# A change to a kernel

A Trainium2 kernel in raw Bass. Each change is traced through the code before it is run; then its result is given, and at the end why.

## The inputs

From the reference program:

~~~python
kernel_name = 'mk_perceiver_d4_seqx_r8_6fdcb4'
~~~

The reference program's inputs, by name, type and shape:

~~~text
x: float32 [16, 64, 128]
ctx_1024: float32 [16, 1601, 128]
mask_BxS2_bf1: bool [16, 1601]
L0_attn_w_qkv: float32 [128, 384]
L0_attn_b_qkv: float32 [384]
L0_attn_w_out: float32 [128, 128]
L0_attn_b_out: float32 [128]
L0_ffn_w_gate: float32 [352, 128]
L0_ffn_w_up: float32 [352, 128]
L0_ffn_w_down: float32 [128, 352]
L1_xattn_Wq: float32 [128, 1024]
L1_xattn_Wk: float32 [128, 1024]
L1_xattn_Wv: float32 [128, 1024]
L1_xattn_Wo: float32 [1024, 128]
L1_xattn_bo: float32 [128]
L1_attn_Wk: float32 [128, 128]
L1_attn_bk: float32 [128]
L1_attn_Wv: float32 [128, 512]
L1_attn_bv: float32 [512]
L1_attn_Wf: float32 [512, 128]
L1_attn_bf: float32 [128]
L1_ffn_gate_w: float32 [8, 128]
L1_ffn_fc1_w: float32 [8, 512, 128]
L1_ffn_fc1_b: float32 [8, 1, 512]
L1_ffn_fc2_w: float32 [8, 512, 128]
L1_ffn_fc2_b: float32 [8, 1, 128]
L2_xattn_w_q: float32 [128, 1024]
L2_xattn_w_k: float32 [128, 1024]
L2_xattn_w_v: float32 [128, 1024]
L2_xattn_w_o: float32 [1024, 128]
L2_attn_weight: float32 [2048, 128]
L2_ffn_w_router: float32 [8, 128]
L2_ffn_b_router: float32 [8]
L2_ffn_w_experts: float32 [8, 128, 128]
L2_ffn_b_experts: float32 [8, 128]
L3_xattn_Wq: float32 [128, 128]
L3_xattn_bq: float32 [128]
L3_xattn_Wk: float32 [128, 128]
L3_xattn_bk: float32 [128]
L3_xattn_Wv: float32 [128, 128]
L3_xattn_bv: float32 [128]
L3_xattn_Wo: float32 [128, 128]
L3_xattn_bo: float32 [128]
L3_attn_w_qkv: float32 [3072, 128]
L3_attn_w_out: float32 [128, 1024]
L3_attn_b_out: float32 [128]
L3_ffn_router_w: float32 [128, 8]
L3_ffn_w1: float32 [8, 128, 128]
L3_ffn_w2: float32 [8, 128, 128]
L3_ffn_shared_gate_up: float32 [128, 256]
L3_ffn_shared_down: float32 [128, 128]
L3_ffn_shared_gate_w: float32 [128, 1]
~~~

## The kernel

This version passes the check below. Parts that the changes do not touch are left out, as marked.

~~~python
from contextlib import ExitStack
import concourse.bass as bass
from concourse import mybir
ALU = mybir.AluOpType
ACT = mybir.ActivationFunctionType
F32 = mybir.dt.float32
F32R = mybir.dt.float32r
I32 = mybir.dt.int32
U8 = mybir.dt.uint8
X = mybir.AxisListType.X
ds = bass.ds
B, S, D = 16, 64, 128
NT = B * S // 128
K = 1601
KC = [(c * 128, min(128, K - c * 128)) for c in range((K + 127) // 128)]
KB = [(c * 512, min(512, K - c * 512)) for c in range((K + 511) // 512)]
H = 16
E = 8
NEG = -1.0e30
LN_EPS = 1e-5
HIGH = -4096
ONE = 1
# ... lines 23 to 26 left out
    def __init__(self, eng, sem, base=0):
        self.eng, self.sem, self.base, self.n = eng, sem, base, 0
# ... lines 29 to 44 left out
        self.xnT = self.keep("xnT", [128, NT * 128])
        self.ident = self.keep("ident", [128, 128])
        self.ones = self.keep("ones", [128, 128])
        self.headmask = self.keep("headmask", [128, H])
        self.bias_row = self.keep("bias_row", [128, D])
# ... lines 50 to 53 left out
    def sem(self, name):
        self.used += 1
        return self.pool[self.used - 1]
    def credit(self, sems):
        for sem in sems:
# ... lines 59 to 63 left out
        for sem in used:
            self.nc.gpsimd.sem_clear(sem)
        self.credit(used)
    def sb(self, st, name, shape, dt=F32):
        self.n += 1
        return st.enter_context(self.nc.sbuf_tensor(f"{name}_{self.n}", shape, dt))
    def ps(self, st, name, shape, dt=F32):
        self.n += 1
        return st.enter_context(self.nc.psum_tensor(f"{name}_{self.n}", shape, dt))
def row_bcast(vec, n=128):
    return vec.rearrange("(a d) -> a d", a=1).to_broadcast([n, vec.shape[0]])
def bc(ap, shape):
    return ap.to_broadcast(shape)
# ... lines 77 to 81 left out
        def _(sp):
            sp.dma_start(c.x[:], c.dram["x"].rearrange("(t b) s d -> (b s) t d", b=2)).then_inc(loaded, 16)
            sp.wait_ge(loaded, 16 + ONE)
# ... lines 85 to 99 left out
def layernorm(c, loads=(), fills=(), late_loads=()):
    nc = c.nc
    HALF = NT // 2
# ... lines 103 to 110 left out
        turned, done = c.sem("xn_turned"), c.sem("xnT_done")
# ... lines 112 to 125 left out
            def _(pool):
                for out, value in fills:
                    pool.memset(out, value).then_inc(filled, 1)
                if fills:
                    pool.wait_ge(filled, len(fills) + ONE)
# ... lines 131 to 137 left out
                def invert(h):
                    dve.wait_ge(std_ready, h + 1 + ONE)
                    part = slice(h * HALF, h * HALF + HALF)
                    dve.reciprocal(inv[:, part], std[:, part]).then_inc(inv_ready, 1)
                def normalise(t):
                    dve.wait_ge(inv_ready, t // HALF + 1 + ONE)
                    dve.tensor_scalar(c.xn[:, t, :], c.x[:, t, :], moments[:, t, 0:1], inv[:, t:t + 1],
                                      ALU.subtract, ALU.mult).then_inc(xn_ready, 1)
# ... lines 146 to 169 left out
            def _(pe):
                for t in range(NT):
                    pe.wait_ge(xn_ready, t + 1 + ONE)
                    pe.transpose(pt[:, t, :], c.xn[:, t, :], c.ident[:]).then_inc(turned, 1)
# ... lines 174 to 177 left out
        turned, copied = c.sem("turned"), c.sem("turn_copied")
        with nc.Block() as block:
            @block.tensor
            def _(pe):
                for n, (out, src) in enumerate(jobs):
                    if n >= 2:
                        pe.wait_ge(copied, n - 1 + ONE)
                    p, f = src.shape
                    pe.transpose(pt[n % 2][0:f, 0:p], src, c.ident[0:p, 0:p]).then_inc(turned, 1)
            @block.vector
            def _(dve):
                for n, (out, src) in enumerate(jobs):
                    p, f = src.shape
                    dve.wait_ge(turned, n + 1 + ONE)
                    dve.tensor_copy(out, pt[n % 2][0:f, 0:p]).then_inc(copied, 1)
                dve.wait_ge(copied, len(jobs) + ONE)
# ... lines 194 to 210 left out
            def _(dve):
                for n, (out, terms) in enumerate(jobs):
                    p, f = out.shape
                    dve.wait_ge(summed, n + 1 + ONE)
                    dve.tensor_copy(out, pm[n % 2][0:p, 0:f]).then_inc(copied, 1)
                dve.wait_ge(copied, len(jobs) + ONE)
# ... lines 217 to 222 left out
        def _(dve):
            for h in range(H):
                dve.tensor_scalar(spread[:, h, :], rhs, c.headmask[:, h:h + 1], None, ALU.mult
                                  ).then_inc(spread_done, 1)
            dve.wait_ge(spread_done, H + ONE)
# ... lines 228 to 318 left out
            def _(act):
                for n in range(1, JOBS, 2):
                    act.wait_ge(made, n + 1 + ONE)
                    act.activation(target(n), bank(n), ACT.Copy,
                                   scale=scale if TURNS <= n < TURNS + 4 else 1.0).then_inc(by_act, 1)
                act.wait_ge(by_act, JOBS // 2 + ONE)
def wide_cross_attention(c, wq, wk, wv, wo, bo, scale, masked):
    nc = c.nc
    NC = len(KC)
    UNITS = 2 * B
    W = H // 2 * S
# ... lines 330 to 335 left out
    with ExitStack() as st:
        M = c.sb(st, "M", [128, H, D])
# ... lines 338 to 350 left out
        li = c.sb(st, "li", [128, 4])
# ... lines 352 to 378 left out
        psT = c.ps(st, "psT", [128, 512])
        psB = c.ps(st, "psB", [128, 512])
        psA = c.ps(st, "psA", [128, 512])
        psY = c.ps(st, "psY", [128, 512])
# ... lines 383 to 388 left out
        acc_turned, max_ready, max_spread = c.sem("acc_turned"), c.sem("max_ready"), c.sem("max_spread")
        shifted, exp_done, used = c.sem("shifted"), c.sem("exp_done"), c.sem("used")
        li_ready, u_ready, u_turned, ut_ready = c.sem("li_ready"), c.sem("u_ready"), c.sem("u_turned"), c.sem("ut_ready")
        y_ready, y_added, x_done = c.sem("y_ready"), c.sem("y_added"), c.sem("x_done")
# ... lines 393 to 395 left out
        def keys(k):
            return KC[k][1]
# ... lines 398 to 479 left out
                def sums(p):
                    pe.wait_ge(ut_ready, 4 * p + 4 + ONE)
                    pe.wait_ge(stat_high, 4 * min(p + 3, NT) + ONE)
                    for h in range(H):
                        last = pe.matmul(psY[:, 0:D], UT[:, h, :, :], N[:, h, :], start=(h == 0), stop=(h == H - 1))
                    last.then_inc(y_ready, 1)
# ... lines 486 to 525 left out
                def exps(u, k):
                    i, n = NC * u + k, keys(k)
                    act.wait_ge(shifted, i + 1 + ONE)
                    act.activation(ST[0:n, i % SLOTS, :], ST[0:n, i % SLOTS, :], ACT.Exp).then_inc(exp_done, 1)
# ... lines 530 to 669 left out
def topk_cross_attention(c, N, QT, WkT, bk):
    nc = c.nc
    NC = len(KC)
    TB = H // 2
    T = B * TB
    HALF = (K + 1) // 2
# ... lines 676 to 687 left out
        P = c.sb(st, "P", [128, 2, K])
        PT = c.sb(st, "PT", [128, 2, NC, 128])
# ... lines 690 to 698 left out
        li = c.sb(st, "li", [128, 2])
        ones = c.sb(st, "ones", [128, 1])
# ... lines 701 to 703 left out
        psT = c.ps(st, "psT", [128, 2, 512])
# ... lines 705 to 718 left out
        folded, listed, max_ready = c.sem("folded"), c.sem("listed"), c.sem("max_ready")
# ... lines 720 to 723 left out
        p_ready, turned, pt_ready = c.sem("p_ready"), c.sem("turned"), c.sem("pt_ready")
        u_ready, li_ready, us_ready = c.sem("u_ready"), c.sem("li_ready"), c.sem("us_ready")
        u_turned, ut_ready = c.sem("u_turned"), c.sem("ut_ready")
        y_ready, y_added = c.sem("y_ready"), c.sem("y_added")
# ... lines 728 to 819 left out
                def sums(p):
                    pe.wait_ge(ut_ready, 2 * TB * (p + 1) + ONE)
                    for h in range(H):
                        last = pe.matmul(psZ[:, 128:256], UT[:, h, :, :], N[:, h, :], start=(h == 0),
                                         stop=(h == H - 1))
                    last.then_inc(y_ready, 1)
# ... lines 826 to 869 left out
                def exps(t):
                    act.wait_ge(max_ready, t + 1 + ONE)
                    if t >= 2:
                        act.wait_ge(p_ready, t - 1 + ONE)
                    act.activation(EX[:, t % 2, :], SS[:, t % 3, 0:K], ACT.Exp, bias=mneg[:, t % 2:t % 2 + 1]
                                   ).then_inc(exp_done, 1)
# ... lines 876 to 1031 left out
                def add(p):
                    dve.wait_ge(y_ready, p + 1 + ONE)
                    dve.tensor_tensor(c.x[:, p, :], c.x[:, p, :], psZ[:, 128:256], ALU.add).then_inc(y_added, 1)
# ... lines 1035 to 1062 left out
def stage_l3_xattn(c):
    nc, d = c.nc, c.dram
    with ExitStack() as st:
# ... lines 1066 to 1068 left out
        bias = c.sb(st, "biases", [128, 3])
        with ExitStack() as s2:
            W = c.sb(s2, "W", [128, 4, D])
            WvN = c.sb(s2, "WvN", [128, D])
            bo = c.sb(s2, "bo", [128, D])
# ... lines 1074 to 1084 left out
def spread_bias(c, col, w, bo):
    nc = c.nc
    with ExitStack() as st:
        cols = c.sb(st, "bias_cols", [128, 128])
        pb = c.ps(st, "bias_ps", [128, D])
        made, summed, done = c.sem("cols_made"), c.sem("bias_summed"), c.sem("bias_done")
        with nc.Block() as block:
            @block.vector
            def _(dve):
                dve.tensor_scalar(cols[:], c.ones[:], col, None, ALU.mult).then_inc(made, 1)
                dve.wait_ge(summed, 1 + ONE)
                if bo is None:
                    dve.tensor_copy(c.bias_row[:], pb[:]).then_inc(done, 1)
                else:
                    dve.tensor_tensor(c.bias_row[:], pb[:], bo[:], ALU.add).then_inc(done, 1)
                dve.wait_ge(done, 1 + ONE)
            @block.tensor
            def _(pe):
                pe.wait_ge(made, 1 + ONE)
                pe.matmul(pb[:], cols[:], w, start=True, stop=True).then_inc(summed, 1)
def project(c, out, w, src, bias, scale):
    nc = c.nc
    with ExitStack() as st:
        pp = c.ps(st, "proj", [128, B * S])
        summed, done = c.sem("proj_summed"), c.sem("proj_done")
        with nc.Block() as block:
            @block.tensor
            def _(pe):
                for n in range(0, B * S, 512):
                    pe.matmul(pp[:, n:n + 512], w, src[:, n:n + 512], start=True, stop=True).then_inc(summed, 1)
            @block.vector
            def _(dve):
# ... lines 1117 to 1119 left out
                else:
                    dve.tensor_scalar(out[:], pp[:], bias, scale, ALU.add, ALU.mult).then_inc(done, 1)
                dve.wait_ge(done, 1 + ONE)
def attention_masks(c, st, kind):
    nc = c.nc
    mask = c.sb(st, "mask", [128, 1, S])
# ... lines 1126 to 1128 left out
    with nc.Block() as block:
        if kind == "h":
            @block.vector
            def _(dve):
                odd = c.ident[:].rearrange("p (b h a e) -> p b h a e", b=2, h=2, e=2)
                link = Link(dve, flagged)
                for b in range(2):
                    link(dve.reduce_sum(halves[:, b:b + 1], odd[:, b, 1, :, 1], axis=X))
                link(dve.tensor_tensor(flag[:], halves[:, 0:1], halves[:, 1:2], ALU.add))
        @block.gpsimd
        def _(pool):
            link = Link(pool, order)
            link(pool.memset(mask[:], 0.0))
            for b in range(2):
                m = mask[b * S:b * S + S, 0, :]
                link(pool.affine_select(out=m, in_=m, compare_op=ALU.is_ge, fill=NEG, base=0,
                                        pattern=[[-1, S]], channel_multiplier=1))
                if kind == "h":
                    for k in range(0, S, 16):
                        mk = mask[b * S:b * S + S, 0, k:k + 16]
                        link(pool.affine_select(out=mk, in_=mk, compare_op=ALU.is_ge, fill=NEG, base=k + 15,
                                                pattern=[[0, 16]], channel_multiplier=-1))
    return mask, flag
LINKS_SA = {"l0": 10, "l1": 7, "l2": 5, "h": 16}
def small_attention(c, kind, W, Wq=None, bq=None, Wk=None, bk=None, M=None, scale=1.0, bv_row=None, Wf=None):
    nc = c.nc
    V = 32 if kind == "l1" else D
    LANES = range(2)
    NI = NT // 2
    with ExitStack() as st:
# ... lines 1159 to 1162 left out
        mask, flag = attention_masks(c, st, kind) if kind != "l2" else (None, None)
        xs, qT, kT = lanes("xs", [128, 128]), lanes("qT", [128, 128]), lanes("kT", [128, 128])
        Kb = lanes("Kb", [128, 2, H, S]) if kind != "h" else None
        Sm, Pn, PT = lanes("Sm", [128, H, S]), lanes("Pn", [128, H, S]), lanes("PT", [128, 8, 128])
        mx, sm = lanes("mx", [128, H, 1]), lanes("sm", [128, H, 1])
        VW = lanes("VW", [128, 2, 8, 2 if kind == "l1" else 1, V])
        if kind == "l0":
            Ksq, qsq, qm2 = lanes("Ksq", [128, 2, H, S]), lanes("qsq", [128, 128]), lanes("qm2", [128, 128])
            hmx = c.sb(st, "hmx", [128, H, S])
        if kind == "l1":
            G, GT = lanes("G", [128, 512]), lanes("GT", [128, 4, 128])
# ... lines 1174 to 1181 left out
        kb_ready, ksq_ready, s_ready = signals("kb_ready"), signals("ksq_ready"), signals("s_ready")
        sq_ready, w_free, sub_ready, e_ready = (signals(n) for n in ("sq_ready", "w_free", "sub_ready", "e_ready"))
        pn_ready, v_ready, vw_ready = signals("pn_ready"), signals("v_ready"), signals("vw_ready")
        turned, pt_ready, o_ready = signals("turned"), signals("pt_ready"), signals("o_ready")
        o_added, g_ready, g_turned = signals("o_added"), signals("g_ready"), signals("g_turned")
        gt_ready, y_ready, x_done = signals("gt_ready"), signals("y_ready"), signals("x_done")
# ... lines 1188 to 1201 left out
        with nc.Block() as block:
            @block.vector
            def _(dve):
                def tokens(i, l, link):
                    dve.tensor_copy(xs[l][:], c.xnT[:, ds(i * 256 + l * 128, 128)]).then_inc(xs_ready[l], 1)
                def operands(i, l, link):
# ... lines 1208 to 1210 left out
                    if kind in ("l0", "l1"):
# ... lines 1212 to 1218 left out
                        dve.tensor_scalar(k, psW[l][:, 512:640], bk, None, ALU.add).then_inc(qk_ready[l], 1)
# ... lines 1220 to 1264 left out
                def weigh(i, l, link):
                    e, m = Pn[l], sm[l]
                    dve.wait_ge(e_ready[l], i * (2 if kind == "h" else 1) + (2 if kind == "h" else 1) + ONE)
# ... lines 1268 to 1278 left out
                    dve.tensor_tensor(e[:], e[:], bc(m[:], [128, H, S]), ALU.mult).then_inc(pn_ready[l], 1)
                def add_bias(i, l, link):
                    dve.wait_ge(o_ready[l], i + 1 + ONE)
                    dve.tensor_tensor(G[l][:], psS[l][:, 0, :], bv_row, ALU.add).then_inc(o_added[l], 1)
                def add(i, l, link):
                    xt = c.x[:, ds(i * 2 + l, 1), :].rearrange("p a d -> p (a d)")
                    if kind == "l1":
                        dve.wait_ge(y_ready[l], i + 1 + ONE)
# ... lines 1287 to 1289 left out
                    else:
                        dve.wait_ge(o_ready[l], i + 1 + ONE)
                        link(dve.tensor_tensor(xt, xt, psS[l][:, 0, 0:128], ALU.add))
                    dve.tensor_tensor(xt, xt, c.bias_row[:], ALU.add).then_inc(x_done[l], 1)
# ... lines 1294 to 1308 left out
            def _(pool):
                if kind == "h":
                    return
                with pool.Fori(0, NI) as i:
                    for l in LANES:
                        pool.wait_ge(qk_ready[l], i + 1 + ONE)
                        for b in range(2):
                            pool.tensor_tensor(
# ... lines 1317 to 1319 left out
                                ).then_inc(kb_ready[l], 1)
            @block.scalar
            def _(act):
                def key_squares(i, l):
                    act.wait_ge(kb_ready[l], i * 2 + 2 + ONE)
                    act.activation(Ksq[l][:], Kb[l][:], ACT.Square).then_inc(ksq_ready[l], 1)
                def dot_squares(i, l):
                    act.wait_ge(s_ready[l], i + 1 + ONE)
                    act.activation(Pn[l][:].rearrange("p h k -> p (h k)"), psS[l][:].rearrange("p a b -> p (a b)"),
                                   ACT.Square).then_inc(sq_ready[l], 1)
                def values(i, l, b):
                    act.wait_ge(v_ready[l], i * 2 + (b + 1) + ONE)
# ... lines 1332 to 1339 left out
                def exps(i, l):
                    if kind == "h":
                        act.wait_ge(sub_ready[l], i * 2 + 1 + ONE)
                        act.activation(A1[l][:], A1[l][:], ACT.Exp).then_inc(e_ready[l], 1)
# ... lines 1344 to 1346 left out
                    act.activation(Pn[l][:], Sm[l][:], ACT.Exp).then_inc(e_ready[l], 1)
                def weights(i, l):
                    act.wait_ge(turned[l], i + 1 + ONE)
                    act.activation(PT[l][:].rearrange("p a t -> p (a t)"), psW[l][:], ACT.Copy
                                   ).then_inc(pt_ready[l], 1)
                def gelu(i, l):
                    act.wait_ge(o_added[l], i + 1 + ONE)
                    act.activation(G[l][:], G[l][:], ACT.Gelu).then_inc(g_ready[l], 1)
# ... lines 1355 to 1367 left out
            def _(pe):
                def project(i, l):
                    pe.wait_ge(xs_ready[l], i + 1 + ONE)
                    if kind == "l0":
                        pe.matmul(psW[l][:, 0:128], Wq, xs[l][:], start=True, stop=True)
                    if kind in ("l0", "l1"):
                        pe.matmul(psW[l][:, 512:640], Wk, xs[l][:], start=True, stop=True).then_inc(proj_ready[l], 1)
# ... lines 1375 to 1381 left out
                def scores(i, l):
                    pe.wait_ge(qk_ready[l], i + 1 + ONE)
                    if kind != "h":
                        pe.wait_ge(kb_ready[l], i * 2 + 2 + ONE)
                    if kind == "l0":
                        pe.wait_ge(ksq_ready[l], i + 1 + ONE)
                    pe.wait_ge(x_done[l], i + ONE)
                    for b in range(2):
# ... lines 1390 to 1398 left out
                        for n in range(2):
                            hs = slice(8 * n, 8 * n + 8)
                            last = pe.matmul(psS[l][r, n, :], qT[l][:, r], Kb[l][:, b, hs, :], start=True, stop=True)
                            if kind == "l0":
                                far = psW[l][r, n * 512:n * 512 + 512]
# ... lines 1404 to 1407 left out
                def values(i, l, b):
                    if kind == "l0":
# ... lines 1410 to 1413 left out
                    for e in range(2):
                        for n in range(0, 8 * V, 512):
                            w = min(512, 8 * V)
                            hs = slice(n // V, (n + w) // V)
                            last = pe.matmul(psW[l][e * 64:e * 64 + 64, n:n + w],
                                             xs[l][:, b * S:b * S + S], W2[:, e, hs, :], start=True, stop=True)
                    last.then_inc(v_ready[l], 1)
                def turn(i, l):
                    pe.wait_ge(pn_ready[l], i + 1 + ONE)
                    pe.wait_ge(vw_ready[l], i * 2 + 2 + ONE)
                    for a in range(8):
                        last = pe.transpose(psW[l][:, a * 128:a * 128 + 128],
                                            Pn[l][:, 2 * a:2 * a + 2, :].rearrange("p h k -> p (h k)"), c.ident[:])
                    last.then_inc(turned[l], 1)
                def sums(i, l):
                    pe.wait_ge(pt_ready[l], i + 1 + ONE)
                    for b in range(2):
                        r = slice(b * S, b * S + S)
                        for a in range(8):
                            if kind == "l1":
                                last = pe.matmul(psS[l][r, 0, a * 64:a * 64 + 64], PT[l][:, a, r],
                                                 VW[l][:, b, a].rearrange("p c v -> p (c v)"), start=True, stop=True)
                            else:
                                last = pe.matmul(psS[l][r, 0, 0:128], PT[l][:, a, r], VW[l][:, b, a, 0, :],
                                                 start=(a == 0), stop=(a == 7))
                    last.then_inc(o_ready[l], 1)
                def turn_gelu(i, l):
                    pe.wait_ge(g_ready[l], i + 1 + ONE)
                    for a in range(4):
                        last = pe.transpose(psW[l][:, a * 128:a * 128 + 128], G[l][:, a * 128:a * 128 + 128],
                                            c.ident[:])
                    last.then_inc(g_turned[l], 1)
                def output(i, l):
                    pe.wait_ge(gt_ready[l], i + 1 + ONE)
                    for a in range(4):
                        last = pe.matmul(psS[l][:, 1, 0:128], GT[l][:, a, :], Wf[:, a, :],
                                         start=(a == 0), stop=(a == 3))
                    last.then_inc(y_ready[l], 1)
                steps = [project]
                steps += [lambda i, l, n=n: project_heads(i, l, n) for n in range(2)] if kind == "h" else []
                steps += [scores]
                steps += [lambda i, l, b=b: values(i, l, b) for b in range(2)]
                steps += [turn, sums]
                steps += [turn_gelu, output] if kind == "l1" else []
                with pe.Fori(0, NI) as i:
# ... lines 1459 to 1482 stand in the diff
        W = c.sb(st, "W", [128, H, 32])
        Wk = c.sb(st, "Wk", [128, D])
        bk = c.sb(st, "bk", [128, 1])
        bv = c.sb(st, "bv", [128, 512])
        Wf = c.sb(st, "Wf", [128, 4, D])
        layernorm(c, [(W[:].rearrange("p h v -> p (h v)"), d["L1_attn_Wv"]), (Wk[:], d["L1_attn_Wk"]),
                     (bk[:], d["L1_attn_bk"].rearrange("(p a) -> p a", a=1)), (bv[:], row_bcast(d["L1_attn_bv"])),
                     (Wf[:], d["L1_attn_Wf"].rearrange("(a p) d -> p a d", p=128)),
                     (c.bias_row[:], row_bcast(d["L1_attn_bf"]))])
        small_attention(c, "l1", W[:], Wk=Wk[:], bk=bk[:], bv_row=bv[:], Wf=Wf)
def stage_l2_attn(c):
    d = c.dram
    with ExitStack() as st:
        W = c.sb(st, "W", [128, H, D])
        layernorm(c, [(W[:], d["L2_attn_weight"].rearrange("(h p) d -> p h d", p=128))], [(c.bias_row[:], 0.0)])
        small_attention(c, "l2", W[:], scale=8.0 ** -0.5)
def stage_l3_attn(c):
    d = c.dram
    with ExitStack() as st:
        M = c.sb(st, "M", [128, H, D])
        W = c.sb(st, "W", [128, H, D])
        with ExitStack() as s2:
            w = c.sb(s2, "w", [128, 3, 8, D])
            wo = c.sb(s2, "wo", [128, 8, 128])
            woT = c.sb(s2, "woT", [128, 8, 128])
            layernorm(c, [(w[:].rearrange("p q a d -> p (q a) d"),
                          d["L3_attn_w_qkv"].rearrange("(a p) d -> p a d", p=128)),
                         (wo[:].rearrange("p a b -> p (a b)"), d["L3_attn_w_out"]),
                         (c.bias_row[:], row_bcast(d["L3_attn_b_out"]))])
            turn_all(c, [(woT[:, a, :], wo[:, a, :]) for a in range(8)])
            def half(t, h):
                return t[(h % 2) * 64:(h % 2) * 64 + 64, h // 2, :]
            multiply_all(c, [(M[:, h, :], [(half(w[:, 0], h), half(w[:, 1], h))]) for h in range(H)]
                         + [(W[:, h, :], [(half(w[:, 2], h), half(woT, h))]) for h in range(H)])
        small_attention(c, "h", W[:], M=M, scale=0.125)
def route(c, st, Wr, br, weights, cap=None):
    nc = c.nc
    coef = c.sb(st, "coef", [128, NT, E])
    with ExitStack() as s:
        p = c.sb(s, "p", [128, NT, E])
        rest = c.sb(s, "rest", [128, NT, E])
        first = c.sb(s, "first", [128, 2, NT, E])
        rank = c.sb(s, "rank", [128, NT, E])
        m = c.sb(s, "m", [128, 2, NT, 1])
# ... lines 1527 to 1529 left out
        ps = c.ps(s, "logits", [128, NT * E])
# ... lines 1531 to 1533 left out
        with nc.Block() as block:
            @block.gpsimd
            def _(pool):
# ... lines 1537 to 1540 left out
                link(pool.affine_select(out=tri[:], in_=tri[:], compare_op=ALU.is_ge, fill=0.0, base=0,
                                        pattern=[[1, 128]], channel_multiplier=-1))
# ... lines 1543 to 1557 left out
            def _(act):
                act.wait_ge(sub, 1 + ONE)
                act.activation(p[:], p[:], ACT.Exp).then_inc(expd, 1)
            @block.vector
            def _(dve):
# ... lines 1563 to 1568 left out
                dve.tensor_tensor(p[:], p[:], bc(r[:], [128, NT, E]), ALU.subtract).then_inc(sub, 1)
# ... lines 1570 to 1615 left out
            def _(pe):
                for t in range(NT):
                    last = pe.matmul(pb[:, t, :], cT[:, t, :], b, start=True, stop=True)
                last.then_inc(summed, 1)
            @block.vector
            def _(dve):
                dve.wait_ge(summed, 1 + ONE)
                dve.tensor_tensor(c.x[:], c.x[:], pb[:], ALU.add).then_inc(added, 1)
                dve.wait_ge(added, 1 + ONE)
def experts(c, coef, w1, w2, C, func, b1=None):
    nc = c.nc
    turn = b1 is not None
    with ExitStack() as st:
# ... lines 1629 to 1635 left out
        psY = c.ps(st, "psY", [128, 2, 512])
# ... lines 1637 to 1639 left out
        h_ready, h_done, y_ready, y_used = (c.sem(n) for n in ("h_ready", "h_done", "y_ready", "y_used"))
        with nc.Block() as block:
# ... lines 1642 to 1647 left out
            def _(sp):
                load(sp, 0, 0)
                load(sp, 1, 1)
                with sp.Fori(0, E // 2 - 1) as i:
                    for j in range(2):
                        sp.wait_ge(y_ready, i * 4 + (2 * j + 2) + ONE)
# ... lines 1654 to 1656 left out
            def _(pe):
                with pe.Fori(0, E // 2) as i:
                    def up(k):
                        j, half = k // 2, k % 2
# ... lines 1661 to 1671 left out
                    def down(k):
# ... lines 1673 to 1680 left out
                        last.then_inc(y_ready, 1)
# ... lines 1682 to 1687 left out
            def _(act):
                with act.Fori(0, E // 2) as i:
                    for k in range(4):
# ... lines 1691 to 1693 left out
                        act.wait_ge(y_ready, i * 4 + (k - 1 if k else 0) + ONE)
                        for q in range(C):
                            act.wait_ge(h_ready, (i * 4 + k) * C + (q + 1) + ONE)
                            act.activation(hT[:, k % 2, q, :], psH[:, q, :], func,
                                           bias=be[:, j, q:q + 1] if turn else 0.0).then_inc(h_done, 1)
            @block.vector
            def _(dve):
                with dve.Fori(0, E // 2) as i:
# ... lines 1702 to 1712 left out
                    def add(k):
                        j, half = k // 2, k % 2
                        dve.wait_ge(coef_ready, i * 2 + (j + 1) + ONE)
                        dve.wait_ge(y_used, i * 4 + k + ONE)
                        dve.wait_ge(y_ready, i * 4 + (k + 1) + ONE)
# ... lines 1718 to 1759 left out
        ps = c.ps(st, "psE", [128, 2, E * D])
# ... lines 1761 to 1781 left out
def stage_l3_ffn(c):
    nc, d = c.nc, c.dram
    with ExitStack() as st:
# ... lines 1785 to 1797 left out
        psY = c.ps(st, "psY", [128, NT, D])
# ... lines 1799 to 1814 left out
            def _(act):
                act.wait_ge(made, 1 + ONE)
                act.activation(gate[:], psG[:], ACT.Silu).then_inc(gated, 1)
                act.activation(sg[:], psg[:], ACT.Sigmoid).then_inc(gated, 1)
# ... lines 1819 to 1834 left out
    link(dve.scalar_tensor_tensor(out=a, in0=v, scalar=-1.0, in1=v, op0=ALU.mult, op1=ALU.max))
    link(dve.tensor_scalar(q, a, 5.0, 2.0, ALU.is_gt, ALU.mult))
    for mid in (3.5, 2.5):
        link(dve.scalar_tensor_tensor(out=q, in0=a, scalar=mid, in1=q, op0=ALU.is_gt, op1=ALU.add))
    link(dve.tensor_scalar(q, q, 2.0, None, ALU.mult))
    for mid in (1.75, 1.25, 0.75, 0.25):
        link(dve.scalar_tensor_tensor(out=q, in0=a, scalar=mid, in1=q, op0=ALU.is_gt, op1=ALU.add))
# ... lines 1842 to 1846 left out
    I = 352
# ... lines 1848 to 1868 left out
                def _(dve):
                    link = Link(dve, order)
                    for v in parts:
                        p, n = v.shape[0], v.shape[1]
                        quantize(dve, link, v, a[0:p, 0:n, :], q[0:p, 0:n, :], s[0:p, 0:n, :], r[0:p, 0:n, :])
# ... lines 1874 to 1892 left out
                def _(act):
                    for t in range(NT):
                        act.wait_ge(made, t + 1 + ONE)
                        act.activation(u[:, t, :], pg[:, t % 2, 0:I], ACT.Silu).then_inc(silu, 1)
                @block.vector
                def _(dve):
                    for t in range(NT):
                        dve.wait_ge(silu, t + 1 + ONE)
                        dve.tensor_tensor(h[:, t, :], u[:, t, :], pu[:, t % 2, 0:I], ALU.mult).then_inc(used, 1)
                    dve.wait_ge(used, NT + ONE)
        quantize_all([h[:].rearrange("p t (n b) -> p (t n) b", b=16)])
        turn_all(c, [(hT[0:n, k, t, :], h[:, t, o:o + n]) for k, (o, n) in enumerate(IC) for t in range(NT)])
        py = c.ps(st, "py", [128, NT, D])
# ... lines 1906 to 1908 left out
            def _(pe):
                for t in range(NT):
                    for k, (o, n) in enumerate(IC):
                        last = pe.matmul(py[:, t, :], hT[0:n, k, t, :], wdT[0:n, k, :], start=(k == 0), stop=(k == 2))
                last.then_inc(summed, 1)
            @block.vector
            def _(dve):
                dve.wait_ge(summed, 1 + ONE)
                dve.tensor_tensor(c.x[:], c.x[:], py[:], ALU.add).then_inc(added, 1)
                dve.wait_ge(added, 1 + ONE)
# ... lines 1919 to 1925 left out
def distances(c, dist):
    nc = c.nc
    NATS, TURNS = 3, 4
    with ExitStack() as st:
# ... lines 1930 to 1943 left out
        psD = c.ps(st, "psD", [128, 4, 512])
# ... lines 1945 to 1947 left out
        turned, copied, squared = c.sem("turned"), c.sem("copied"), c.sem("squared")
        halved, own_squares, own_norms = c.sem("xm2_ready"), c.sem("own_squares"), c.sem("own_norms")
        made, clamped, rooted = c.sem("made"), c.sem("clamped"), c.sem("rooted")
        with nc.Block() as block:
# ... lines 1952 to 1971 left out
            def _(pe):
                def turn(b):
# ... lines 1974 to 2057 left out
ROWS = (K + BLOCKS - 1) // BLOCKS
FROM = [(r * ROWS, min(ROWS, K - r * ROWS)) for r in range(BLOCKS)]
CG = 16
def by_block(pool, link, tile, values):
    link(pool.memset(tile, values[-1]))
    for r in range(BLOCKS - 1, 0, -1):
        link(pool.affine_select(out=tile, in_=tile, compare_op=ALU.is_ge, fill=values[r - 1], base=-r * B,
                                pattern=[[0, 1]], channel_multiplier=1))
# ... lines 2066 to 2068 left out
    G = 4
# ... lines 2070 to 2081 left out
            rows = c.sb(s2, "rows", [128, 2, G + 1, ROWS + 1])
# ... lines 2083 to 2270 left out
        part = c.sb(st, "part", [128, 1])
# ... lines 2272 to 2287 left out
                def _(pool):
                    link = Link(pool, rows_made)
                    link(pool.iota(row[:], pattern=[[128, len(KC)]], base=1, channel_multiplier=1,
                                   allow_small_or_imprecise_dtypes=True))
                    link(pool.tensor_scalar(row_next[:], row[:], 1.0, None, ALU.add))
# ... lines 2293 to 2301 left out
                def _(act):
                    for n in range(S):
                        act.wait_ge(placed, n + 1 + ONE)
                        act.activation(taken[:, S - 1 - n:S - n], ps_taken[n % 4][:], ACT.Copy).then_inc(kept, 1)
# ... lines 2306 to 2326 left out
        after = c.sb(st, "after", [128, 2, 256])
# ... lines 2328 to 2369 left out
                def add(half):
                    t = slice(half * 4, half * 4 + 4)
                    dve.wait_ge(summed_up, 8 * half + 8 + ONE)
                    dve.tensor_tensor(c.x[:, t, :], c.x[:, t, :], psX[:, t, :], ALU.add).then_inc(added, 1)
# ... lines 2374 to 2399 left out
            def _(sp):
                sp.dma_start(out.rearrange("(t b) s d -> (b s) t d", b=2), c.x[:]).then_inc(stored, 16)
                sp.wait_ge(stored, 16 + ONE)
# ... lines 2403 to 2418 left out
~~~

## The check

Each version is built for the chip and then run in the instruction-level simulator with its race detector on. The run must end, and the outputs must be finite and agree with the reference within bounds. A version can fail by a data race, a semaphore race, a deadlock, NaN or inf, wrong values, a read of memory that it has not written, or a refusal by the build. The simulator fills memory that was never written with NaN and refuses most reads of bytes that still belong to an earlier tile. The race detector takes semaphore waits and drains, with what follows from them, as order. Queue order serves between TensorE's matmuls and transposes, except in the row-tile case below; on another engine it does not order a compute instruction's write after an earlier compute instruction's read, whatever the distance. It also counts as data races, when nothing orders them, two engines on one PSUM bank and 32-partition quadrant, reads included; two matmuls from different row tiles of one tiling mode into one bank and quadrant; and two Pool instructions in which different Q7 cores both read or both write the same 16 partitions, the cores being counted from each operand's start partition. A wait on an engine's compute instruction covers its earlier compute instructions. Most reads of SBUF or PSUM bytes last written under another tensor's name are refused, padding included.

## Change 1, to the kernel above

~~~diff
--- before.py
+++ after.py
@@ -1459,24 +1459,318 @@
                     for step in steps:
                         for l in LANES:
                             step(i, l)
+def attention_distance_scores(c, Wqkv, bias, Wo):
+    nc = c.nc
+    EPS = 1e-6
+    G = 8
+    HALF = B * S // 2
+    Wq, Wk, Wv = Wqkv[:, 0, :], Wqkv[:, 1, :], Wqkv[:, 2, :]
+    with ExitStack() as st:
+        qT = c.sb(st, "qT", [128, B * S])
+        qm2 = c.sb(st, "qm2", [128, B * S])
+        qsq = c.sb(st, "qsq", [128, B * S])
+        kT = c.sb(st, "kT", [128, B * S])
+        mask = c.sb(st, "mask", [128, 1, S])
+        group_mask = c.sb(st, "group_mask", [128, G, 1])
+        group_rows = c.sb(st, "group_rows", [128, G, S])
+        Kb = c.sb(st, "Kb", [128, 2, 2, G, S])
+        Ksq = c.sb(st, "Ksq", [128, 2, 2, G, S])
+        V = c.sb(st, "V", [128, B, 8, 2, 9])
+        R = c.sb(st, "R", [128, 2, H, S])
+        P = c.sb(st, "P", [128, 3, H, S])
+        mx = c.sb(st, "mx", [128, 2, H])
+        nmx = c.sb(st, "nmx", [128, 2, H])
+        PT = c.sb(st, "PT", [128, 2, 8, 128])
+        li = c.sb(st, "li", [128, H, 1])
+        O = c.sb(st, "O", [128, 2, H, 8])
+        OT = c.sb(st, "OT", [128, 2, 128])
+        psF = c.ps(st, "psF", [128, 2, 2, 512])
+        psD = c.ps(st, "psD", [128, 2, 512])
+        psT = c.ps(st, "psT", [128, 4, 128])
+        psM = c.ps(st, "psM", [128, 512])
+        psO = psM[:, 0:144].rearrange("p (h v) -> p h v", v=9)
+        psOT, psY = psM[:, 144:272], psM[:, 272:400]
+        q_made, k_made, v_made = c.sem("q_made"), c.sem("k_made"), c.sem("v_made")
+        q_ready, qsq_raw, q_forms = c.sem("q_ready"), c.sem("qsq_raw"), c.sem("q_forms")
+        k_ready, v_ready, v_filled = c.sem("k_ready"), c.sem("v_ready"), c.sem("v_filled")
+        pool_order, mask_ready, biased = c.sem("pool_order"), c.sem("mask_ready"), c.sem("x_biased")
+        kb_ready, ksq_ready, dots_ready, far_ready = (c.sem(n) for n in ("kb_ready", "ksq_ready", "dots_ready", "far_ready"))
+        squared, inverted, mixed, masked = (c.sem(n) for n in ("squared", "inverted", "mixed", "masked"))
+        max_found, max_ready, e_ready = c.sem("max_found"), c.sem("max_ready"), c.sem("e_ready")
+        turned, pt_ready, o_ready = c.sem("turned"), c.sem("pt_ready"), c.sem("o_ready")
+        li_ready, o_normed, o_turned = c.sem("li_ready"), c.sem("o_normed"), c.sem("o_turned")
+        ot_ready, y_ready, y_added = c.sem("ot_ready"), c.sem("y_ready"), c.sem("y_added")
+        def rows(n):
+            return slice(n * S, n * S + S)
+        with nc.Block() as block:
+            @block.gpsimd
+            def _(pool):
+                def keys(t):
+                    pool.wait_ge(k_ready, t // 4 + 1 + ONE)
+                    if t == 0:
+                        pool.wait_ge(mask_ready, 1 + ONE)
+                    if t >= 2:
+                        pool.wait_ge(far_ready, t - 1 + ONE)
+                        pool.wait_ge(dots_ready, t - 1 + ONE)
+                    for b in range(2):
+                        own = kT[:, t * 128 + b * S:t * 128 + b * S + S].rearrange("p (a s) -> p a s", a=1)
+                        pool.tensor_tensor(Kb[:, t % 2, b], bc(own, [128, G, S]), bc(group_mask[:], [128, G, S]),
+                                           ALU.mult).then_inc(kb_ready, 1)
+                def mix(t):
+                    p = P[:, t % 3]
+                    pool.wait_ge(squared, t + 1 + ONE)
+                    pool.wait_ge(inverted, t + 1 + ONE)
+                    pool.tensor_tensor(p, p, R[:, t % 2], ALU.mult).then_inc(mixed, 1)
+                    pool.wait_ge(mixed, t + 1 + ONE)
+                    pool.tensor_tensor(p, p, bc(mask[:], [128, H, S]), ALU.add).then_inc(masked, 1)
+                pool.tensor_tensor(group_mask[:, :, 0], c.headmask[:, 0:G], c.headmask[:, G:H], ALU.add
+                                   ).then_inc(mask_ready, 1)
+                link = Link(pool, pool_order)
+                link(pool.memset(mask[:], 0.0))
+                for b in range(2):
+                    m = mask[rows(b), 0, :]
+                    link(pool.affine_select(out=m, in_=m, compare_op=ALU.is_ge, fill=NEG, base=0, pattern=[[-1, S]],
+                                            channel_multiplier=1))
+                keys(0)
+                pool.memset(V[:], 0.0).then_inc(v_filled, 1)
+                pool.wait_ge(v_filled, 1 + ONE)
+                for e in range(2):
+                    pool.memset(V[rows(e), :, :, e, 8:9], 1.0).then_inc(v_filled, 1)
+                pool.wait_ge(v_filled, 3 + ONE)
+                keys(1)
+                pool.tensor_tensor(c.x[:], c.x[:], bc(c.bias_row[:].rearrange("p (a d) -> p a d", a=1), [128, NT, D]),
+                                   ALU.add).then_inc(biased, 1)
+                for t in range(NT):
+                    mix(t)
+                    if t + 2 < NT:
+                        keys(t + 2)
+            @block.tensor
+            def _(pe):
+                def project(n):
+                    cols = slice(n * HALF, n * HALF + HALF)
+                    pe.matmul(psF[:, 1, n, :], Wk, c.xnT[:, cols], start=True, stop=True).then_inc(k_made, 1)
+                    pe.matmul(psF[:, 0, n, :], Wq, c.xnT[:, cols], start=True, stop=True).then_inc(q_made, 1)
+                def values(p):
+                    out = psM if p % 2 == 0 else psT[:].rearrange("p a t -> p (a t)")
+                    if p >= 2:
+                        pe.wait_ge(v_ready, 2 * (p - 1) + ONE)
+                    for n in range(4):
+                        own = c.xnT[:, (4 * p + n) * S:(4 * p + n) * S + S]
+                        for e in range(2):
+                            last = pe.matmul(out[rows(e), n * 128:n * 128 + 128], own, Wv, start=True, stop=True)
+                    last.then_inc(v_made, 1)
+                def dots(t):
+                    pe.wait_ge(kb_ready, 2 * t + 2 + ONE)
+                    pe.wait_ge(q_ready, 2 + ONE)
+                    if t:
+                        pe.wait_ge(squared, t + ONE)
+                    for b in range(2):
+                        own = slice(t * 128 + b * S, t * 128 + b * S + S)
+                        for g in range(2):
+                            last = pe.matmul(psD[rows(b), g, :], qT[rows(g), own], Kb[rows(g), t % 2, b], start=True,
+                                             stop=True)
+                    last.then_inc(dots_ready, 1)
+                def far(t, part):
+                    if part == 0:
+                        pe.wait_ge(q_forms, 5 + ONE)
+                        if t == 0:
+                            pe.wait_ge(k_ready, 2 + ONE)
+                            pe.wait_ge(qsq_raw, 2 + ONE)
+                        if t >= 2:
+                            pe.wait_ge(inverted, t - 1 + ONE)
+                    if part == 2:
+                        pe.wait_ge(ksq_ready, t + 1 + ONE)
+                    for b in range(2):
+                        own = slice(t * 128 + b * S, t * 128 + b * S + S)
+                        for g in range(2):
+                            q, k = [(qsq[rows(g), own], group_rows[rows(g)]), (qm2[rows(g), own], Kb[rows(g), t % 2, b]),
+                                    (c.ones[rows(g), 0:S], Ksq[rows(g), t % 2, b])][part]
+                            last = pe.matmul(psF[rows(b), t % 2, g, :], q, k, start=(part == 0), stop=(part == 2))
+                    if part == 2:
+                        last.then_inc(far_ready, 1)
+                def turn(t, half):
+                    pe.wait_ge(e_ready, 2 * t + half + 1 + ONE)
+                    if t == 0 and half == 0:
+                        pe.wait_ge(v_ready, 8 + ONE)
+                    elif t or half:
+                        pe.wait_ge(pt_ready, 2 * t + half + ONE)
+                    for a in range(4):
+                        h = 8 * half + 2 * a
+                        last = pe.transpose(psT[:, a, :], P[:, t % 3, h:h + 2, :].rearrange("p h k -> p (h k)"), c.ident[:])
+                    last.then_inc(turned, 1)
+                def sums(t):
+                    pe.wait_ge(pt_ready, 2 * t + 2 + ONE)
+                    for a in range(8):
+                        for b in range(2):
+                            last = pe.matmul(psO[rows(b), 2 * a:2 * a + 2, :], PT[:, t % 2, a, rows(b)],
+                                             V[:, 2 * t + b, a, :, :], start=True, stop=True)
+                    last.then_inc(o_ready, 1)
+                def turn_sums(t):
+                    pe.wait_ge(o_normed, t + 1 + ONE)
+                    pe.transpose(psOT, O[:, t % 2].rearrange("p h v -> p (h v)"), c.ident[:]).then_inc(o_turned, 1)
+                def output(t):
+                    pe.wait_ge(ot_ready, t + 1 + ONE)
+                    pe.matmul(psY, OT[:, t % 2, :], Wo, start=True, stop=True).then_inc(y_ready, 1)
+                for n in range(2):
+                    project(n)
+                values(0)
+                values(1)
+                dots(0)
+                for part in range(3):
+                    far(0, part)
+                values(2)
+                values(3)
+                for i in range(NT + 4):
+                    if i == 2:
+                        pe.wait_ge(v_ready, 8 + ONE)
+                    if 0 <= i - 3 < NT:
+                        if i >= 5:
+                            pe.wait_ge(y_added, i - 4 + ONE)
+                        if i == 4:
+                            pe.wait_ge(ot_ready, 1 + ONE)
+                        turn_sums(i - 3)
+                    if 0 <= i - 4 < NT:
+                        output(i - 4)
+                    for part in range(3):
+                        if part == 0 and i + 1 < NT:
+                            dots(i + 1)
+                        if i + 1 < NT:
+                            far(i + 1, part)
+                        if part < 2 and 0 <= i - 2 < NT:
+                            turn(i - 2, part)
+                    if 0 <= i - 2 < NT:
+                        sums(i - 2)
+            @block.scalar
+            def _(act):
+                def query(n):
+                    cols = slice(n * HALF, n * HALF + HALF)
+                    act.wait_ge(q_made, n + 1 + ONE)
+                    act.activation(qT[:, cols], psF[:, 0, n, :], ACT.Identity, bias=bias[:, 0:1]).then_inc(q_ready, 1)
+                    act.activation(qsq[:, cols], psF[:, 0, n, :], ACT.Square, bias=bias[:, 0:1]).then_inc(qsq_raw, 1)
+                def key_squares(t):
+                    act.wait_ge(kb_ready, 2 * t + 2 + ONE)
+                    if t >= 2:
+                        act.wait_ge(far_ready, t - 1 + ONE)
+                    act.activation(Ksq[:, t % 2], Kb[:, t % 2], ACT.Square).then_inc(ksq_ready, 1)
+                def dot_squares(t):
+                    act.wait_ge(dots_ready, t + 1 + ONE)
+                    if t >= 3:
+                        act.wait_ge(turned, 2 * (t - 2) + ONE)
+                    act.activation(P[:, t % 3].rearrange("p h k -> p (h k)"), psD[:].rearrange("p g n -> p (g n)"),
+                                   ACT.Square).then_inc(squared, 1)
+                def exps(t, half):
+                    act.wait_ge(max_ready, t + 1 + ONE)
+                    for h in range(8 * half, 8 * half + 8):
+                        last = act.activation(P[:, t % 3, h, :], P[:, t % 3, h, :], ACT.Exp, bias=nmx[:, t % 2, h:h + 1])
+                    last.then_inc(e_ready, 1)
+                def weights(t, half):
+                    act.wait_ge(turned, 2 * t + half + 1 + ONE)
+                    if t >= 2:
+                        act.wait_ge(o_ready, t - 1 + ONE)
+                    act.activation(PT[:, t % 2, 4 * half:4 * half + 4, :], psT[:], ACT.Copy).then_inc(pt_ready, 1)
+                for n in range(2):
+                    query(n)
+                key_squares(0)
+                dot_squares(0)
+                key_squares(1)
+                for i in range(NT + 2):
+                    if 0 <= i - 2:
+                        exps(i - 2, 0)
+                        exps(i - 2, 1)
+                        weights(i - 2, 0)
+                        weights(i - 2, 1)
+                    if i + 1 < NT:
+                        dot_squares(i + 1)
+                    if i + 2 < NT:
+                        key_squares(i + 2)
+            @block.vector
+            def _(dve):
+                def key(n):
+                    cols = slice(n * HALF, n * HALF + HALF)
+                    dve.wait_ge(k_made, n + 1 + ONE)
+                    dve.tensor_scalar(kT[:, cols], psF[:, 1, n, :], bias[:, 1:2], None, ALU.add).then_inc(k_ready, 1)
+                def query_forms(n):
+                    cols = slice(n * HALF, n * HALF + HALF)
+                    dve.wait_ge(q_ready, n + 1 + ONE)
+                    dve.tensor_scalar(qm2[:, cols], qT[:, cols], -2.0, None, ALU.mult).then_inc(q_forms, 1)
+                    dve.wait_ge(qsq_raw, n + 1 + ONE)
+                    dve.tensor_scalar(qsq[:, cols], qsq[:, cols], EPS / 8, None, ALU.add).then_inc(q_forms, 1)
+                def values(p):
+                    src = psM[:] if p % 2 == 0 else psT[:].rearrange("p a t -> p (a t)")
+                    dve.wait_ge(v_made, p + 1 + ONE)
+                    if p == 0:
+                        dve.wait_ge(v_filled, 3 + ONE)
+                    for e in range(2):
+                        own = src[rows(e), :].rearrange("p (n a e v) -> p n a e v", n=4, a=8, e=2)[:, :, :, e, :]
+                        dve.tensor_copy(V[rows(e), 4 * p:4 * p + 4, :, e, 0:8], own).then_inc(v_ready, 1)
+                def invert(t):
+                    dve.wait_ge(far_ready, t + 1 + ONE)
+                    if t >= 2:
+                        dve.wait_ge(mixed, t - 1 + ONE)
+                    dve.reciprocal(R[:, t % 2].rearrange("p h k -> p (h k)"),
+                                   psF[:, t % 2].rearrange("p g n -> p (g n)")).then_inc(inverted, 1)
+                def find_max(t):
+                    dve.wait_ge(masked, t + 1 + ONE)
+                    dve.reduce_max(mx[:, t % 2, :], P[:, t % 3], axis=X).then_inc(max_found, 1)
+                    dve.wait_ge(max_found, t + 1 + ONE)
+                    if t >= 2:
+                        dve.wait_ge(e_ready, 2 * (t - 1) + ONE)
+                    dve.tensor_scalar(nmx[:, t % 2, :], mx[:, t % 2, :], -1.0, None, ALU.mult).then_inc(max_ready, 1)
+                def normalise(t):
+                    dve.wait_ge(o_ready, t + 1 + ONE)
+                    if t:
+                        dve.wait_ge(o_normed, t + ONE)
+                    dve.reciprocal(li[:, :, 0], psO[:, :, 8]).then_inc(li_ready, 1)
+                    dve.wait_ge(li_ready, t + 1 + ONE)
+                    if t >= 2:
+                        dve.wait_ge(o_turned, t - 1 + ONE)
+                    dve.tensor_tensor(O[:, t % 2], psO[:, :, 0:8], bc(li[:], [128, H, 8]), ALU.mult).then_inc(o_normed, 1)
+                def turned_sums(t):
+                    dve.wait_ge(o_turned, t + 1 + ONE)
+                    if t:
+                        dve.wait_ge(y_ready, t + ONE)
+                    dve.tensor_copy(OT[:, t % 2, :], psOT).then_inc(ot_ready, 1)
+                def add(t):
+                    dve.wait_ge(y_ready, t + 1 + ONE)
+                    if t == 0:
+                        dve.wait_ge(biased, 1 + ONE)
+                    dve.tensor_tensor(c.x[:, t, :], c.x[:, t, :], psY, ALU.add).then_inc(y_added, 1)
+                key(0)
+                key(1)
+                query_forms(0)
+                query_forms(1)
+                dve.wait_ge(mask_ready, 1 + ONE)
+                dve.tensor_copy(group_rows[:], bc(group_mask[:], [128, G, S])).then_inc(q_forms, 1)
+                values(0)
+                values(1)
+                for i in range(NT + 4):
+                    if i < NT:
+                        invert(i)
+                    if i == 0:
+                        values(2)
+                        values(3)
+                    if 0 <= i - 1 < NT:
+                        find_max(i - 1)
+                    if 0 <= i - 2 < NT:
+                        normalise(i - 2)
+                    if 0 <= i - 3 < NT:
+                        turned_sums(i - 3)
+                    if 0 <= i - 4 < NT:
+                        add(i - 4)
+                dve.wait_ge(y_added, NT + ONE)
 def stage_l0_attn(c):
     d = c.dram
     with ExitStack() as st:
-        W = c.sb(st, "W", [128, H, D])
         Wqkv = c.sb(st, "Wqkv", [128, 3, D])
         bias = c.sb(st, "bias", [128, 3])
-        with ExitStack() as s2:
-            Wo = c.sb(s2, "Wo", [128, D])
-            bo = c.sb(s2, "bo", [128, D])
-            WvT = c.sb(s2, "WvT", [128, D])
-            layernorm(c, [(Wqkv[:].rearrange("p a d -> p (a d)"), d["L0_attn_w_qkv"]), (Wo[:], d["L0_attn_w_out"]),
-                         (bo[:], row_bcast(d["L0_attn_b_out"]))]
-                     + [(bias[:, n:n + 1], d["L0_attn_b_qkv"][n * D:n * D + D].rearrange("(p a) -> p a", a=1))
-                        for n in range(3)])
-            turn_all(c, [(WvT[:], Wqkv[:, 2, :])])
-            head_blocks(c, s2, WvT[:], Wo[:], W)
-            spread_bias(c, bias[:, 2:3], Wo[:], bo)
-        small_attention(c, "l0", W[:], Wq=Wqkv[:, 0, :], bq=bias[:, 0:1], Wk=Wqkv[:, 1, :], bk=bias[:, 1:2])
+        Wo = c.sb(st, "Wo", [128, D])
+        bo = c.sb(st, "bo", [128, D])
+        layernorm(c, [(Wqkv[:].rearrange("p a d -> p (a d)"), d["L0_attn_w_qkv"]), (Wo[:], d["L0_attn_w_out"]),
+                     (bo[:], row_bcast(d["L0_attn_b_out"]))]
+                 + [(bias[:, n:n + 1], d["L0_attn_b_qkv"][n * D:n * D + D].rearrange("(p a) -> p a", a=1))
+                    for n in range(3)])
+        spread_bias(c, bias[:, 2:3], Wo[:], bo)
+        attention_distance_scores(c, Wqkv, bias, Wo[:])
 def stage_l1_attn(c):
     d = c.dram
     with ExitStack() as st:
~~~

### Trace

1. The hunk, in order.
 - New `attention_distance_scores`. PSUM: `psF` 4 banks, `psD` 2, `psT` 1, and `psM` 1, which holds `psO` (columns 0-143), `psOT` (144-271) and `psY` (272-399). SBUF: `qT`, `qm2`, `qsq`, `kT`, `Kb`, `Ksq` (2 slots), `R` (2), `P` (3), `PT`, `O`, `OT` (2 each), `V` and masks. It takes 32 new semaphores.
 - Pool: masks, `keys`, `V` fills, bias added to `c.x`, `mix`.
 - PE: `project`, `values`, `dots`, `far`, `turn`, `sums`, `turn_sums`, `output`, over `range(NT + 4)`.
 - ACT: `query`, squares, `exps`, `weights`. DVE: `key`, `query_forms`, `values`, `invert`, `find_max`, `normalise`, `turned_sums`, `add`.
 - `stage_l0_attn` drops `turn_all`, `head_blocks` and `small_attention` "l0", and calls the new function.

2. Space. PSUM is 8 KiB + 4 KiB + 2 KiB + 2 KiB = 16 KiB, exactly eight banks; `spread_bias` closes its own stack first. SBUF growth is about 72 KiB here, with `W` and small attention's buffers gone. The length of the semaphore pool is left out.

3. Row tiles. Could two row tiles write one bank and quadrant? `dots` writes `psD[rows(b), g, :]` from `qT[rows(g), own]`, so row tile g always meets bank g. `far` writes `psF[rows(b), t % 2, g, :]`, again one bank per g. The three `far` parts accumulate with start only on part 0, and the interleaved `dots` and `turn` use other banks. The group survives.

4. Prelude. `far(0)` overwrites banks 0-1 read by `query`: it waits `q_forms` 5 and `qsq_raw` 2. `far(1)` overwrites banks 2-3 read by `key`: PE already waited `k_ready` 2. `values(2)` reuses `psM` after `v_ready` 2, which is both copies of `values(0)`; `values(3)` waits `v_ready` 4. Every byte of `V` is set by `pool.memset(V[:], 0.0)` before the ones and the copies, with `v_filled` waits between. The two ones memsets touch disjoint partitions.

5. Pool slots. `keys(2)` overwrites `Kb` slot 0 after `far_ready` 1 and `dots_ready` 1. ACT's read in `key_squares(0)` is covered because part 2 of `far(0)` waited `ksq_ready` 1. `mix` waits `mixed` before its second instruction. `invert(2)` waits `mixed` 1 before writing `R` slot 0.

6. `P`, `PT`, `psT`, `psD`. `dot_squares(3)` waits `turned` 2, both halves of turn 0. `turn(1, 0)` waits `pt_ready` 2. `weights(2, …)` waits `o_ready` 1. `dots(1)` waits `squared` 1. Each reuse has its reader's count.

7. DVE write after its own read. `reduce_max` at t=2 rewrites `mx` slot 0, read by `tensor_scalar` at t=0. Does anything order them? DVE trip i=2 ran `normalise(0)`, which waits `o_ready` 1. That follows `pt_ready`, `turned`, `e_ready` and so `max_ready` 1, so the read was complete. For a middle trip, t=5 at i=6 follows `normalise(3)` at i=5, which implies `max_ready` 4. `nmx` is covered by `e_ready`, `li` by `o_normed`, `O` by `o_turned`, `OT` by `y_ready`.

8. Bank `psM`, first trips. PE's order per trip is `turn_sums(i-3)`, `output(i-4)`, `sums(i-2)`; DVE's is `normalise(i-2)`, `turned_sums(i-3)`, `add(i-4)`.
 - i=2: `sums(0)` comes after `v_ready` 8.
 - i=3: `turn_sums(0)` waits `o_normed` 1; DVE next needs `o_ready` 2, the end of PE's trip.
 - i=4: `pe.wait_ge(ot_ready, 1 + ONE)` and `o_normed` 2 finish DVE's trip 3.

9. Middle trip i=6. `pe.wait_ge(y_added, i - 4 + ONE)` asks for two adds, `add(0)` and `add(1)`; `add(1)` ends DVE's trip 5. DVE's trip 6 starts with `normalise(4)`, which waits `o_ready` 5, given by `sums(4)` at the end of PE's trip 6. Accesses alternate strictly, so neither the bank nor the bytes conflict.

10. Trip i=10 has no `sums`. PE issues `turn_sums(7)` after `y_added` 6, then `output(6)` after `ot_ready` 7. DVE's `turned_sums(7)` could start on `o_turned` 8 alone while `output(6)` writes the same bank, but `dve.wait_ge(y_ready, t + ONE)` with t=7 requires seven outputs, 0 to 6. That closes trip 10.

11. Trip i=11. The `y_added` wait sits inside `if 0 <= i - 3 < NT:`; i-3 is 8, so the branch and its wait are skipped. `output(7)` runs with only `pe.wait_ge(ot_ready, t + 1 + ONE)`, eight copies, the eighth being `turned_sums(7)`. On DVE that copy is followed in trip 10 by `add(6)`, which reads `psY` once `y_ready` reaches 7. Does any PE wait cover `add(6)`? The last `y_added` wait was count 6 at i=10, covering adds 0 to 5. The count 8 of `ot_ready` covers instructions up to `turned_sums(7)`, and `add(6)` comes after it. Thus `output(7)` writes `psM[:, 272:400]` with nothing ordering it after `add(6)` reading those columns. Once `ot_ready` reaches 8, both are ready together. The Trainium skill's PSUM page says a TensorE write and a VectorE read of one bank and quadrant at once are a collision that the hardware neither arbitrates nor stalls. `add(6)` could also take tile 7's values.

12. Does DVE order the pair from the other side? `add(6)` needs only `y_ready` 7, met by `output(6)`; it does not precede `output(7)` by any semaphore.

13. Deadlock. DVE's trip i-1 needs `far(i-1)`, issued in PE's trip i-2, so PE's `y_added` wait at trip i can be met. ACT's `dot_squares(3)` needs `turned` 2, and PE reaches those turns after `dots(3)`, whose `squared` 3 comes from ACT's trip 1. `keys(3)` follows `mix(1)`, which needs `squared` 2 and `inverted` 2, both available. No cycle appears.

14. Values. `Kb` keeps head g of each 64-partition half, and the distance is q² + eps − 2qk + k², as `qsq`, `qm2` and `Ksq` supply. The diagonal stays unmasked, so sums are positive.

15. Weighing. The one fault found is the last output against the next-to-last add in `psY`, unordered on every schedule, in the last trip. The forecast is a data race reported on `psM`.

Verdict before the run: it fails with a data race (chance of passing: 4 in 100).

### Result

The version failed with a data race.

~~~text
PsumBankConflict: PSUM bank conflict (core 0): PE WRITE(psM_82) and the earlier DVE READ(psM_82) both use PSUM bank 7, partitions 0-31, and nothing orders them: the earlier instruction is DVE instruction #706 and engine PE is only synchronized with DVE instructions through #705.
Prior Instruction I-5888 : DVE TensorTensor wait:S[stage_sem_b_42]>=8 out=[dt.float32@x_set+768:[[1024, 128], [1, 128]]] in=[dt.float32@x_set+768:[[1024, 128], [1, 128]], dt.float32@psM_82_set+272:[[512, 128], [1, 128]]] op=AluOpType.add  update:S[stage_sem_b_43]++1
Current Instruction I-5477 :  PE Matmult wait:S[stage_sem_b_41]>=9 out=[dt.float32@psM_82_set+272:[[512, 128], [1, 128]]] in=[dt.float32@Wo_52_set:[[128, 128], [1, 128]], dt.float32@OT_78_set+128:[[256, 128], [1, 128]]] start_tensor_calc=True stop_tensor_calc=True tile_size=(128, 128) tile_position=(0, 0)  update:S[stage_sem_b_42]++1
~~~

## Trying a fix

Step 11 found this fault. DVE #706, reading `psM_82` columns 272-399 and waiting for 8, is `add(6)`. The PE matmul waiting for 9 is `output(7)`: `ot_ready` reaches only #705, `turned_sums(7)`. PE needs the seventh `y_added` in trip 11, so the existing wait has to leave the `i - 3` branch.

~~~diff
--- before.py
+++ after.py
@@ -1624,7 +1624,7 @@
                     if i == 2:
                         pe.wait_ge(v_ready, 8 + ONE)
+                    if i >= 5:
+                        pe.wait_ge(y_added, i - 4 + ONE)
                     if 0 <= i - 3 < NT:
-                        if i >= 5:
-                            pe.wait_ge(y_added, i - 4 + ONE)
                         if i == 4:
                             pe.wait_ge(ot_ready, 1 + ONE)
~~~

Trips 5 to 10 keep their waits and order. Trip 11 now waits for seven adds before `output(7)`. `add(6)` needs only seven outputs, the last issued in trip 10, so no cycle forms; `add(7)` increments only after `output(7)`, behind the new wait. No space or semaphore is added. The remaining risk is a fault in another bank or in the values that the first report hid; the other printed slot reuses appear ordered. Chance of passing: 90 in 100.

The patched version passed the check.

The pass confirms that the seventh `y_added` before `output(7)` removes the reported conflict and that no other fault stops this check; the patched version was not run on a chip. The patch cures the fault. The wait stays where it was for trips 5 to 10 and is added in trip 11, where it gives up only the overlap of `add(6)` with `output(7)`, which was the fault. By the code (not run), a second wait for `i - 4` adds directly before `output(i - 4)` would also do, but only if the first stays before `turn_sums(i - 3)`: that transpose writes the same bank, and `o_normed` alone does not cover `add(i - 5)`, which follows `normalise(i - 3)` on DVE.

## Why change 1 failed

The deciding rule is that a TensorE write and a VectorE read of one PSUM bank and quadrant need a semaphore order. It stands in the check and in the Trainium skill's PSUM page, which makes such a meeting a hardware error with wrong data. A run on a chip could give wrong data in this way (not run). Before the change, `pe.wait_ge(x_done[l], i + ONE)` in `scores` stood under no condition, so every trip waited for the earlier adds.

The trace in hindsight. Step 11 decided it and named the exact pair, with the right counts. Step 12 correctly excludes an order from the DVE side.

One number is off. Step 2 says "SBUF growth is about 72 KiB": the new function's buffers sum to about 73.6 KiB per partition, and that is their size, not growth net of the removed ones. Nothing rested on it.

The semaphore pool's length in step 2 is on left-out lines; the version built and was simulated, so it did not stop there. The pass of the patched version supports the space, deadlock and value findings of steps 2, 13 and 14 under the check.

To carry over. When a software-pipelined loop puts a buffer-reuse wait inside the condition of one stage, run the drain trips by hand: another stage that reuses the same buffer, or in PSUM the same bank and quadrant at any columns, may still run after that condition has turned false.
